# A change to a kernel

A Trainium2 kernel in raw Bass for eight cores. Each change is traced through the code before it is run; then its result is given, and at the end why.

## The inputs

From the reference program:

~~~python
kernel_name = 'mk_sandwich_d1_jaxref_2048_fb4429'
def setup_inputs(seed: int = 0):
    np.random.seed(seed)
    _w = jnp.asarray
    def _L0_attn_setup():
        import jax, jax.numpy as jnp
        import numpy as np
        DIM = 2048
        HEADS = 32
        WINDOW = 8
        B = 4
        N = 197
        def _local_mask(w, n):
            i = jnp.arange(n)[:, None]
            j = jnp.arange(n)[None, :]
            d = jnp.abs(i - j).astype(jnp.float32)
            in_win = (j >= i - w) & (j < i + w)
            return jnp.where(in_win, (w - d / 2.0) / w, 0.0)
        key = jax.random.key(seed)
        k1, k2, k3, k4 = jax.random.split(key, 4)
        x = jax.random.normal(k1, (B, N, DIM), dtype=jnp.float32)
        qkv_w = jax.random.normal(k2, (3 * DIM, DIM), dtype=jnp.float32) * 0.02
        proj_w = jax.random.normal(k3, (DIM, DIM), dtype=jnp.float32) * 0.02
        proj_b = jax.random.normal(k4, (DIM,), dtype=jnp.float32) * 0.02
        return {'x': x, 'qkv_w': qkv_w, 'proj_w': proj_w, 'proj_b': proj_b}
    _L0_attn_in = _L0_attn_setup()
    def _L0_ffn_setup():
        import jax, jax.numpy as jnp
        import numpy as np
        D_IN = 2048
        D_OUT = 2048
        EPS = 1e-05
        key = jax.random.key(seed)
        k_x, k_w = jax.random.split(key)
        x = jax.random.normal(k_x, (8, 2048, D_IN), dtype=jnp.float32)
        weight = jax.random.normal(k_w, (D_OUT, D_IN), dtype=jnp.float32)
        gamma = jnp.ones((D_OUT,), dtype=jnp.float32)
        beta = jnp.zeros((D_OUT,), dtype=jnp.float32)
        ln_weight = jnp.ones((D_IN,), dtype=jnp.float32)
        ln_bias = jnp.zeros((D_IN,), dtype=jnp.float32)
        return {'x': x, 'weight': weight, 'gamma': gamma, 'beta': beta, 'ln_weight': ln_weight, 'ln_bias': ln_bias}
    _L0_ffn_in = _L0_ffn_setup()
    _d = {
        "L0_attn_x": _L0_attn_in["x"],
        "L0_attn_qkv_w": _L0_attn_in["qkv_w"],
        "L0_attn_proj_w": _L0_attn_in["proj_w"],
        "L0_attn_proj_b": _L0_attn_in["proj_b"],
        "L0_ffn_weight": _L0_ffn_in["weight"],
        "L0_ffn_gamma": _L0_ffn_in["gamma"],
        "L0_ffn_beta": _L0_ffn_in["beta"],
        "L0_ffn_ln_weight": _L0_ffn_in["ln_weight"],
        "L0_ffn_ln_bias": _L0_ffn_in["ln_bias"],
    }
    _x0 = _d["L0_attn_x"]
    _d["L0_attn_x"] = jax.random.normal(jax.random.fold_in(jax.random.key(seed), 1), (1, 8192, 2048), dtype=_x0.dtype)
    del _x0
    return _d
~~~

## The kernel

This version passes the check below. Parts that the changes do not touch are left out, as marked.

~~~python
import numpy as np
import ml_dtypes
import concourse.bass as bass
import concourse.mybir as mybir
from concourse.bass_utils import run_bass_kernel_spmd
F32 = mybir.dt.float32
BF16 = mybir.dt.bfloat16
FP8 = mybir.dt.float8e4
U8 = mybir.dt.uint8
AF = mybir.ActivationFunctionType
ALU = mybir.AluOpType
AX = mybir.AxisListType
D = 2048
HD = 64
NCORES = 8
OWN = 1024
HALO = 8
NT = 8
TOK = OWN + 2 * HALO
KWIN = 144
KG = 347
SW = NT * KWIN
PSTEP = 5 * 128
NEG = -1.0e30
EPS = 1e-5
SEQ = 8192
NB = 512
HALFW = 8 * NB
FULLW = 16 * NB
VROW = 8 * 128
V_ITEMS = ([(0, vt) for vt in range(8)] + [(0, 8)] + [(1, vt) for vt in range(8)]
           + [(2, vt) for vt in range(8)] + [(2, 8)] + [(3, vt) for vt in range(8)])
STEPS = 64
LAG_S = 3
LAG_T = LAG_S + 3
QUERIES = 2 * KWIN
ACT_APPLIES = (0, 5, 7)
LEAD = 1
FFN0 = 1 + NT - LEAD
SLOTS = FFN0 + NT
NBANK = 6
HS = 1024
ATT_STRIPS = 27
class Count:
    def __init__(self, nc, name):
        self.sem = nc.alloc_semaphore(name)
        self.n = 0
    def on(self, inst):
        self.n += 1
        inst.then_inc(self.sem, 1)
        return self.n
def build_program():
    nc = bass.Bass("TRN2", target_bir_lowering=False)
    x_hbm = nc.dram_tensor("x_shard", [OWN + 2 * HALO, D], F32, kind="ExternalInput").ap()
    qk_strips = nc.dram_tensor("qk_strips", [32, 128, 16, 128], F32, kind="ExternalInput").ap()
    v_w = nc.dram_tensor("v_w", [4, 128, FULLW], F32, kind="ExternalInput").ap()
    proj_wt = nc.dram_tensor("proj_wt", [4, 128, FULLW], F32, kind="ExternalInput").ap()
    ffn_wt = nc.dram_tensor("ffn_wt", [D, D], F32, kind="ExternalInput").ap()
    bias_bc = nc.dram_tensor("bias_bc", [3, 128, D], F32, kind="ExternalInput").ap()
    lnwb_bc = nc.dram_tensor("lnwb_bc", [2, 128, D], BF16, kind="ExternalInput").ap()
    masks = nc.dram_tensor("masks", [2, 128, SW], BF16, kind="ExternalInput").ap()
    ident_in = nc.dram_tensor("ident", [128, 128], BF16, kind="ExternalInput").ap()
    y_hbm = nc.dram_tensor("y_scratch", [OWN, D], F32, kind="Internal").ap()
    sc_scr = nc.dram_tensor("sc_scr", [1], F32, kind="Internal").ap()
    out_hbm = nc.dram_tensor("out", [OWN, D], F32, kind="ExternalOutput").ap()
    def sem(name):
        return nc.alloc_semaphore(name)
    base = (nc.sbuf_base + 63) // 64 * 64
    at_small = base
# ... lines 70 to 72 left out
    at_lnT = at_wp + 32768
    at_v = at_lnT + 32 * TOK
    at_f = at_v + 16 * VROW * 2
    size_f = 69760
    nc.alloc_sbuf_tensor("arena", [128, at_f + size_f - nc.sbuf_base], U8)
    def place(name, cols, dtype, at, rows=128):
        return nc.alloc_sbuf_tensor_at(name, [rows, cols], dtype, offset=at)
    ident = place("identb", 128, BF16, at_small)
    rolled = place("rolledb", 128, BF16, at_small + 256)
    tst = place("tst", NT * 16, F32, at_small + 512)
    amaxc = place("amaxc", 32, F32, at_small + 1024)
    bnst = place("bnst", 9 * 24, F32, at_small + 1152)
# ... lines 85 to 103 left out
    VTOK = place("VTOK", 16 * VROW, BF16, at_v)
# ... lines 105 to 109 left out
    pstrip = place("pstrip", 2 * PSTEP, BF16, at_f + 49280)
    vhal = place("vhal", NB, F32, at_f + 60032, rows=64)
    QT = place("QT", 2 * OWN, BF16, at_f + 51840)
    tstrip = place("tstrip", 12 * KWIN, F32, at_f + 55936)
    ptbuf = place("ptbuf", 8 * 128, BF16, at_f + 62848)
    ptail = place("ptail", 2 * 64, BF16, at_f + 64896)
    maskm = place("maskm", SW, BF16, at_f + 65152)
    maskb = place("maskb", SW, BF16, at_f + 67456)
    lnw = place("lnw", D, BF16, at_f + 8192)
    lnb = place("lnb", D, BF16, at_f + 12288)
    ymid = place("ymid", D, F32, at_f + 49152)
# ... lines 121 to 128 left out
    attnT3 = attnT[:].rearrange("p (k c) -> p k c", c=OWN)
# ... lines 130 to 132 left out
    banks = [nc.alloc_psum_tensor(f"bank{i}", [128, NB], F32) for i in range(8)]
    vbanks = banks[0:4]
    tpx = [banks[4][:].bitcast(BF16), banks[5][:].bitcast(BF16)]
    qkbanks = banks[0:3]
    sbanks = banks[3:5]
    tbank = banks[5][:].bitcast(BF16)
    obank = banks[6]
    mbanks = [banks[7], banks[2], banks[0], banks[1], banks[3], banks[4]]
    tpe = [banks[5][:].bitcast(BF16), banks[6][:].bitcast(BF16)]
    ident_in_sem = sem("ident_in")
    consts = sem("consts")
    var_ready = sem("x_var_ready")
    padded = sem("padded")
# ... lines 146 to 160 left out
    def xs(u):
        slot = (u - 1) % 5
        if u == 0:
            return xhalo[:]
        return xbuf[:, slot * D:(slot + 1) * D] if slot < 3 else (xbuf3 if slot == 3 else xbuf4)[:]
    def x_rows(u):
        return 2 * HALO if u == 0 else 128
    def x_applied(u):
        count = len([i for i in range(u + 1) if (i in ACT_APPLIES) == (u in ACT_APPLIES)])
        return (applied_s if u in ACT_APPLIES else applied_v), count
    def ls(u):
        return lnbf[:, u % 2 * D:(u % 2 + 1) * D]
    def mvc(u, i, n=1):
        return mv[:, 4 * u + i:4 * u + i + n]
    def x_evac(u, half):
        src = tpx[half].rearrange("p (k c) -> p k c", c=128)
        parts = [(0, 0, 8), (8, 8 + OWN, 8)] if u == 0 else [(0, 8 + 128 * (u - 1), 128)]
        return [(lnT3[:, half * 8:(half + 1) * 8, do:do + wd], src[:, :, so:so + wd]) for so, do, wd in parts]
    def v_evac(n):
        ng, vt = V_ITEMS[n]
        return (VTOK4[:, 4 * ng:4 * ng + 4, vt, :], vbanks[n % 4][:].rearrange("p (h c) -> p h c", c=128))
    def v_end(ng, b, h2):
        p0 = 32 * (2 * (b % 2) + h2)
        return Vt4[p0:p0 + 16, 4 * ng:4 * ng + 4, b // 2, 64 * h2:64 * h2 + 64]
    def v_by_dve(n):
        return V_ITEMS[n][1] == 8 or n % 2 == 0
    def v_evacuated(n):
        count = len([i for i in range(n + 1) if v_by_dve(i) == v_by_dve(n)])
        return (v_evv if v_by_dve(n) else v_evs), count
# ... lines 190 to 202 left out
    exped = sem("exped")
    recip = sem("recip")
    normed = sem("normed")
    p_tr = sem("p_transposed")
    p_ev = sem("p_evacuated")
    o_mm = sem("o_mm")
    o_evv = sem("o_evacuated_v")
    o_evs = sem("o_evacuated_s")
    fw_in = [sem("f_w_in0"), sem("f_w_in1")]
    signed = sem("f_signed")
    amaxed = sem("f_amaxed")
    def step(g):
        return 0 <= g < STEPS
    def wslot(n):
        return wbf[:, (n % 4) * D:(n % 4 + 1) * D]
    def qt(ph):
        return QT[:, (ph % 2) * OWN:(ph % 2 + 1) * OWN]
    def ktz(ph):
        return KTz[:, (ph % 2) * 2 * TOK:(ph % 2 + 1) * 2 * TOK].rearrange("p (h c) -> p h c", c=TOK)
    def ts(g):
        return tstrip[:, (g % 3) * 4 * KWIN:(g % 3 + 1) * 4 * KWIN]
    def ts3(g):
        return ts(g).rearrange("p (u c) -> p u c", c=KWIN)
    def pu(g):
        return pstrip[:, (g % 2) * PSTEP:(g % 2) * PSTEP + 512].rearrange("p (u c) -> p u c", c=128)
    def p_ends(g):
        return pstrip[:, (g % 2) * PSTEP + 512:(g % 2 + 1) * PSTEP]
    def pt(g):
        return ptbuf[:, (g % 2) * 512:(g % 2 + 1) * 512]
    def pt_end(g, i):
        return ptail[64 * i:64 * i + 64, (g % 2) * 64 + 32 * i:(g % 2) * 64 + 32 * i + 32].rearrange(
            "p (h c) -> p h c", c=16)
    def window(mask_, g, i):
        b = 2 * (g % 4) + i
        return mask_[:, b * KWIN:(b + 1) * KWIN][:, None, :].broadcast_to([128, 2, KWIN])
    def neg_max(g):
        return soft[:, (g % 4) * 12:(g % 4) * 12 + 4]
    def total(g):
        return soft[:, (g % 4) * 12 + 4:(g % 4) * 12 + 8]
    def rtotal(g):
        return soft[:, (g % 4) * 12 + 8:(g % 4) * 12 + 12]
    def done_groups(G, half):
        return [n for n in range(5 * STEPS // 4) if step(G) and (16 * n + 15) // 10 == 2 * G + half]
    def o_out(g, h2):
        ph, i = divmod(g, 4)
        return (attnT[h2 * 64:h2 * 64 + 64, ph * OWN + 256 * i:ph * OWN + 256 * i + 256]
                .rearrange("p (b c) -> p b c", c=128),
                obank[h2 * 64:h2 * 64 + 64, :].rearrange("p (b h c) -> p b h c", h=2, c=128)[:, :, h2, :])
    def fw_strip(i):
        return ffn_wt[(i // 2) * 128:(i // 2 + 1) * 128, (i % 2) * HS:(i % 2 + 1) * HS]
    def fw_slot(i):
        return fwstage[:, (i % 2) * HS:(i % 2 + 1) * HS]
    def fw_sign(i):
        return Wf[:, (i // 2) * 2 * VROW + (i % 2) * HS:(i // 2) * 2 * VROW + (i % 2 + 1) * HS]
    def att_strip(G):
        kc, odd = divmod(G - 11, 4)
        i = 2 * kc + odd // 2
        return i if kc >= 0 and odd % 2 == 0 and i < ATT_STRIPS else None
    lead = [("p", t_, ng) for t_, ng in ((0, 0), (0, 1), (1, 0), (1, 1), (2, 0), (2, 1), (0, 2), (0, 3))]
    rest = [("p", t_, ng) for t_ in range(LEAD, NT) for ng in range(4) if ("p", t_, ng) not in lead]
    ffn = [("f", t_, ng) for t_ in range(NT) for ng in range(4)]
    order = lead + rest + ffn
    gidx = {g: i for i, g in enumerate(order)}
    early = [(i, kc) for i in range(4) for kc in range(14)]
    wp_in = [sem(f"p_w_in{ng}") for ng in range(4)]
    projb_in = sem("projb_in")
    lnp_in = [sem("lnw_in"), sem("lnb_in")]
# ... lines 270 to 281 left out
    y_out = sem("t_y_out")
    y_sq = sem("t_y_sq")
    xn_made = sem("t_xn_made")
    half_tr = sem("t_half_transposed")
    tev_v = sem("t_tr_evac_v")
    tev_s = sem("t_tr_evac_s")
    col_max = sem("t_col_max")
    all_max = sem("t_all_max")
    max_out = sem("t_max_out")
    max_in = sem("t_max_in")
    y_in = [sem("t_y_in0"), sem("t_y_in1")]
# ... lines 293 to 302 left out
    out_made = sem("t_out_made")
# ... lines 304 to 306 left out
    def sc(t_, i, n=1):
        return tst[:, t_ * 16 + i:t_ * 16 + i + n]
    def at(t_):
        return abuf[:, (t_ % 3) * D:(t_ % 3 + 1) * D]
    def xb(t_):
        return xnb[:, (t_ % 2) * D:(t_ % 2 + 1) * D]
    def ft(t_):
        return fbuf[:, (t_ % 3) * D:(t_ % 3 + 1) * D]
    def yt(t_):
        return ybuf[:, (t_ % 2) * D:(t_ % 2 + 1) * D]
    def bank(i):
        return mbanks[i % NBANK][:]
    def halfT(t_, half):
        return (attnT3[:, half * 8:(half + 1) * 8, 128 * t_:128 * t_ + 128],
                tpe[half].rearrange("p (k c) -> p k c", c=128))
    def block(ap, ng):
        return ap[:, ng * NB:(ng + 1) * NB]
    def tail_strips(s):
        return range(ATT_STRIPS + 3 * (s - 1), min(32, ATT_STRIPS + 3 * s)) if s >= 1 else range(0)
    def job(j):
        return 0 <= j < NT
    def turned(s):
        return s - 3 if job(s - 3) else None
    with nc.Block() as blk:
        @blk.sync
        def _(q):
            q.dma_start(out=xhalo[0:8, :], in_=x_hbm[0:8, :]).then_inc(x_in[0], 16)
            q.dma_start(out=xhalo[8:16, :], in_=x_hbm[OWN + HALO:OWN + 2 * HALO, :]).then_inc(x_in[0], 16)
            q.dma_start(out=ident[:], in_=ident_in).then_inc(ident_in_sem, 16)
            q.wait_ge(*x_applied(7))
            q.wait_ge(*x_applied(8))
            q.dma_start(out=maskm[:], in_=masks[0]).then_inc(mask_in[0], 16)
            q.dma_start(out=maskb[:], in_=masks[1]).then_inc(mask_in[1], 16)
            q.dma_start(out=projb[:], in_=bias_bc[0]).then_inc(projb_in, 16)
            for i in range(32):
                if i >= 2:
                    q.wait_ge(signed, i - 1)
                    q.wait_ge(amaxed, i - 1)
                q.dma_start(out=fw_slot(i), in_=fw_strip(i)).then_inc(fw_in[i % 2], 16)
            q.wait_ge(all_max, 1)
            q.dma_start(out=sc_scr[None, :], in_=srow[:]).then_inc(max_out, 16)
            q.wait_ge(max_out, 16)
            q.dma_start(out=scalev[:], in_=sc_scr[None, :].to_broadcast((128, 1))).then_inc(max_in, 16)
            q.wait_ge(bank_mm, gidx[("p", NT - 1, 3)] + 1)
            q.dma_start(out=gam[:], in_=bias_bc[1]).then_inc(gb_in[0], 16)
            q.dma_start(out=bet[:], in_=bias_bc[2]).then_inc(gb_in[1], 16)
            for t_ in range(NT):
                q.wait_ge(y_out, 16 * (t_ + 1))
                if t_ >= 2:
                    q.wait_ge(out_made, t_ - 1)
                q.dma_start(out=yt(t_), in_=y_hbm[128 * t_:128 * t_ + 128, :]).then_inc(y_in[t_ % 2], 16)
            for ng in range(4):
                q.wait_ge(out_made, NT + ng)
                q.dma_start(out=block(out_hbm[OWN - 128:OWN, :], ng), in_=block(ft(NT - 1), ng)).then_inc(last_out, 16)
            q.wait_ge(last_out, 64)
        @blk.gpsimd
        def _(g_):
            def load_x(u):
                if u >= 6:
                    g_.wait_ge(*x_applied(u - 5))
                g_.dma_start(out=xs(u), in_=x_hbm[HALO + 128 * (u - 1):HALO + 128 * u, :]).then_inc(x_in[u], 16)
            def load_quarter(i):
                c0 = i * 4 * NB
                g_.dma_start(out=vwbf[:, c0:c0 + 4 * NB], in_=v_w[0][:, c0:c0 + 4 * NB]).then_inc(vq_in[i], 16)
            def load_v(ng):
                g_.dma_start(out=vwbf[:, (ng % 2) * FULLW:(ng % 2 + 1) * FULLW], in_=v_w[ng]
                             ).then_inc(vw_in[ng - 1], 16)
            def load_strip(n):
                if n >= 4:
                    g_.wait_ge(group_mm, 5 * (n // 2 - 1))
                g_.dma_start(out=wslot(n), in_=qk_strips[n // 2 + 16 * (n % 2)].rearrange("p k c -> p (k c)")
                             ).then_inc(qk_in[n % 4], 16)
            def load_proj(ng):
                g_.dma_start(out=Wp[:, ng * FULLW:(ng + 1) * FULLW], in_=proj_wt[ng]).then_inc(wp_in[ng], 16)
            def bias(g, i):
                g_.wait_ge(masked, 2 * g + i + 1)
                g_.tensor_add(ts3(g)[:, 2 * i:2 * i + 2, :], ts3(g)[:, 2 * i:2 * i + 2, :],
                              window(maskb, g, i)).then_inc(biased, 1)
# ... lines 385 to 420 left out
            for G in range(STEPS + LAG_T):
# ... lines 422 to 424 left out
                if G == STEPS:
                    g_.wait_ge(group_mm, 5 * STEPS // 4)
                    load_proj(2)
                    load_proj(3)
# ... lines 429 to 431 left out
                if step(r_):
                    g_.wait_ge(recip, r_ + 1)
                    if r_ >= 2:
                        g_.wait_ge(p_tr, r_ - 1)
                    g_.tensor_mul(p_ends(r_).rearrange("p (u c) -> p u c", c=32)[:, :, 0:16], ts3(r_)[:, :, 128:KWIN],
                                  rtotal(r_)[:, :, None].broadcast_to([128, 4, 16]))
                    g_.tensor_mul(pu(r_), ts3(r_)[:, :, 0:128],
                                  rtotal(r_)[:, :, None].broadcast_to([128, 4, 128])).then_inc(normed, 1)
                if step(g):
                    bias(g, 0)
# ... lines 442 to 462 left out
        def _(t):
# ... lines 464 to 474 left out
            def v_bank_free(n):
                if n >= 4:
                    t.wait_ge(*v_evacuated(n - 4))
            def v_part(n, i):
                v_tile(n, 4 * i, 4 * i + 4)
            def v_tile(n, k0, k1):
                ng, vt = V_ITEMS[n]
                if k0 == 0:
                    if vt == 0 and ng:
                        t.wait_ge(vw_in[ng - 1], 16)
                    t.wait_ge(tx_v, min(vt + 1, 8) + 1)
                    t.wait_ge(tx_s, min(vt + 1, 8) + 1)
                    v_bank_free(n)
                if n == 0:
                    t.wait_ge(vq_in[k0 // 4], 16)
                for kc in range(k0, k1):
                    last = t.matmul(vbanks[n % 4][:], lnT[:, kc * TOK + 128 * vt:kc * TOK + 128 * vt + 128],
                                    vwbf[:, (ng % 2) * FULLW + kc * NB:(ng % 2) * FULLW + (kc + 1) * NB],
                                    start=(kc == 0), stop=(kc == 15))
                if k1 == 16:
                    last.then_inc(tile_mm, 1)
            def v_halos(n):
                ng = V_ITEMS[n][0]
                t.wait_ge(vw_in[ng], 16)
                t.wait_ge(tx_v, 9)
                t.wait_ge(tx_s, 9)
                v_bank_free(n)
                for k8 in range(8):
                    for q in range(4):
                        kc = q // 2 * 8 + k8
                        last = t.matmul(vbanks[n % 4][32 * q:32 * q + 2 * HALO, :],
                                        lnT[:, kc * TOK + OWN:kc * TOK + OWN + 2 * HALO],
                                        vwbf[:, (q % 2) * FULLW + kc * NB:(q % 2) * FULLW + (kc + 1) * NB],
                                        start=(k8 == 0), stop=(k8 == 7))
                last.then_inc(tile_mm, 1)
            def qk(n0, n1):
                for n in range(n0, n1):
                    gg, kc = divmod(n, 16)
                    ph, gi = divmod(gg, 5)
                    is_k, c0, wd = groups[gi]
                    if kc == 0:
                        if gi < 2:
                            t.wait_ge(qk_in[(2 * ph + gi) % 4], 16 * ((2 * ph + gi) // 4 + 1))
                        if gg < 3:
                            t.wait_ge(*v_evacuated([32, 33, 30][gg]))
                        else:
                            p0, g0 = divmod(gg - 3, 5)
                            if groups[g0][0]:
                                t.wait_ge(k_evv, 3 * p0 + k_through[g0])
                                t.wait_ge(k_evs, 3 * p0 + k_through[g0])
                            else:
                                t.wait_ge(q_ev, 2 * p0 + q_through[g0])
                    last = t.matmul(qkbanks[gg % 3][:, 0:wd],
                                    wslot(2 * ph + is_k)[:, kc * 128:(kc + 1) * 128],
                                    lnT[:, kc * TOK + c0:kc * TOK + c0 + wd],
                                    start=(kc == 0), stop=(kc == 15))
                    if kc == 15:
                        last.then_inc(group_mm, 1)
            def scores(g, i):
                ph, b = g // 4, 2 * (g % 4) + i
                t.wait_ge(q_ev, 2 * ph + b // 4 + 1)
                t.wait_ge(k_evv, 3 * ph + (128 * b + KWIN - 1) // KG + 1)
                t.wait_ge(k_evs, 3 * ph + (128 * b + KWIN - 1) // KG + 1)
                if 2 * g + i >= 2:
                    t.wait_ge(masked, 2 * g + i - 1)
                elif i == 0:
                    t.wait_ge(*v_evacuated(31))
                t.matmul(sbanks[i][:, 0:QUERIES], qt(ph)[:, 128 * b:128 * b + 128],
                         ktz(ph)[:, :, 128 * b:128 * b + KWIN], start=True, stop=True).then_inc(score_mm, 1)
            def transposes(g):
                t.wait_ge(normed, g + 1)
                if g:
                    t.wait_ge(p_ev, g)
                for u in range(4):
                    t.transpose(tbank[:, u * 128:u * 128 + 128], pu(g)[:, u, :], ident[:])
                last = t.transpose(tbank[:, 512:640], p_ends(g), rolled[:])
                last.then_inc(p_tr, 1)
            def values(g):
                ph = g // 4
                t.wait_ge(p_ev, g + 1)
                if g == 0:
                    t.wait_ge(vt_made, 56)
                else:
                    t.wait_ge(o_evv, g)
                    t.wait_ge(o_evs, g)
                for i in range(2):
                    t.matmul(obank[:, i * 256:i * 256 + 256], VTOK4[:, ph, 2 * (g % 4) + i, :],
                             pt(g)[:, i * 256:i * 256 + 256], start=(i == 0), stop=False)
                last = t.matmul(obank[:].rearrange("p (u c) -> p u c", c=128)[:, :, 112:128], Vt4[:, ph, g % 4, :],
                                ptail[:, (g % 2) * 64:(g % 2) * 64 + 64], start=False, stop=True)
                last.then_inc(o_mm, 1)
            def tail_mm(i, k0, k1):
                stage, t_, ng = order[i]
                for kc in range(k0, k1):
                    if i < 4 and kc in (0, 14, 15):
                        t.wait_ge(o_evv, 4 * max(kc + 1, 14))
                        t.wait_ge(o_evs, 4 * max(kc + 1, 14))
                    if kc == 0:
                        if stage == "p" and t_ < 3:
                            t.wait_ge(wp_in[ng], 16)
                        if i >= NBANK:
                            t.wait_ge(evacd, i - NBANK + 1)
                        elif i == 1 or i == 3:
                            t.wait_ge(k_evv, 45 + k_through[i + 1])
                            t.wait_ge(k_evs, 45 + k_through[i + 1])
                        elif i == 2:
                            t.wait_ge(q_ev, 32)
                        elif i >= 4:
                            t.wait_ge(masked, 2 * STEPS + i - 5)
                    rhs = (Wp[:, (ng * 16 + kc) * NB:(ng * 16 + kc + 1) * NB] if stage == "p"
                           else Wf[:, kc * 2 * VROW + ng * NB:kc * 2 * VROW + (ng + 1) * NB])
                    last = t.matmul(bank(i), attnT[:, kc * OWN + 128 * t_:kc * OWN + 128 * t_ + 128], rhs,
                                    start=(kc == 0), stop=(kc == 15))
                if k1 == 16:
                    last.then_inc(bank_mm, 1)
            t.wait_ge(ident_in_sem, 16)
            x_transposes(0)
            x_transposes(1)
# ... lines 593 to 630 left out
                    v_halos(n)
                else:
                    v_tile(n, 0, 16)
            t.wait_ge(padded, 4)
            for G in range(STEPS + LAG_T):
                g, h = G - LAG_S, G - LAG_T
                def between(part):
                    if step(G):
                        qk(20 * G + 5 * part, 20 * G + 5 * part + 5)
                    else:
                        p = 4 * (G - STEPS) + part
                        for i, kc in early[p * 56 // (4 * LAG_T):(p + 1) * 56 // (4 * LAG_T)]:
                            tail_mm(i, kc, kc + 1)
                if step(h):
                    transposes(h)
                between(0)
                if step(g):
                    scores(g, 0)
# ... lines 649 to 652 left out
                between(3)
                if step(h):
                    values(h)
            for i in range(4):
                tail_mm(i, 14, 16)
            for i in range(4, len(lead)):
                tail_mm(i, 0, 16)
            for s_ in range(1, SLOTS):
                stage, t_ = ("p", s_ - 1 + LEAD) if s_ < FFN0 else ("f", s_ - FFN0)
                if s_ == FFN0:
                    t.wait_ge(signed, 32)
                if stage == "f":
                    t.wait_ge(tev_v, t_ + 1)
                    t.wait_ge(tev_s, t_ + 1)
                for ng in range(4):
                    if gidx[(stage, t_, ng)] >= len(lead):
                        tail_mm(gidx[(stage, t_, ng)], 0, 16)
                    j = turned(s_)
                    if ng == 0 and j is not None:
                        t.wait_ge(xn_made, j + 1)
                        for half in range(2):
                            if j:
                                t.wait_ge(tev_v if half == 0 else tev_s, j)
                            for k8 in range(8):
                                kc = half * 8 + k8
                                last = t.transpose(tpe[half][:, k8 * 128:(k8 + 1) * 128],
                                                   xb(j)[:, kc * 128:(kc + 1) * 128], ident[:])
                            last.then_inc(half_tr, 1)
        @blk.scalar
        def _(s):
            def x_copy(u):
                s.wait_ge(half_tx, 2 * u + 2)
                for dst, src in x_evac(u, 1):
                    last = s.copy(dst, src)
                last.then_inc(tx_s, 1)
            def v_copy(n):
                s.wait_ge(tile_mm, n + 1)
                if V_ITEMS[n][1] == 8:
                    if n > 8:
                        s.wait_ge(*v_evacuated(8))
                    for i in range(2):
                        s.copy(vhal[32 * i:32 * i + 2 * HALO, :],
                               vbanks[n % 4][64 + 32 * i:64 + 32 * i + 2 * HALO, :]).then_inc(v_half, 1)
                    return
                dst, src = v_evac(n)
                s.copy(dst, src).then_inc(v_evs, 1)
            def k_copy(gg):
                ph, gi = divmod(gg, 5)
                is_k, c0, wd = groups[gi]
                if is_k:
                    s.wait_ge(group_mm, gg + 1)
                    if ph >= 2:
                        s.wait_ge(score_mm, 8 * (ph - 1))
                    s.copy(ktz(ph)[64:128, 1, c0:c0 + wd], qkbanks[gg % 3][64:128, 0:wd]).then_inc(k_evs, 1)
            def sign(i):
                if i < ATT_STRIPS:
                    s.wait_ge(o_mm, 4 * (i // 2 + 1))
                s.wait_ge(fw_in[i % 2], 16 * (i // 2 + 1))
                s.activation(fw_sign(i), fw_slot(i), AF.Sign, saturate=False).then_inc(signed, 1)
            def rstd(dst, src, n, ready, eps, scale=1.0):
                s.wait_ge(ready, n)
                s.wait_ge(s_own.sem, s_own.on(s.activation(dst, src, AF.Ln, bias=eps[:], scale=scale)))
                return s.activation(dst, dst, AF.Exp, scale=-0.5)
            def x_rstd(u):
                rstd(mvc(u, 2), mvc(u, 1), u + 1, var_ready, epsv).then_inc(rstd_ready, 1)
            def x_apply(u):
                rows = x_rows(u)
                s.wait_ge(var_ready, u + 1)
                s.wait_ge(s_own.sem, s_own.on(s.activation(mvc(u, 2)[0:rows], mvc(u, 1)[0:rows], AF.Ln,
                                                          bias=epsv[0:rows, :])))
                s.wait_ge(s_own.sem, s_own.on(s.activation(mvc(u, 2)[0:rows], mvc(u, 2)[0:rows], AF.Exp, scale=-0.5)))
                s.wait_ge(s_own.sem, s_own.on(s.activation(mvc(u, 3)[0:rows], mvc(u, 0)[0:rows], AF.Identity,
                                                          scale=mvc(u, 2)[0:rows])))
                if u >= 2:
                    s.wait_ge(half_tx, 2 * (u - 2) + 2)
                s.activation(ls(u)[0:rows, :], xs(u), AF.Identity, scale=mvc(u, 2)[0:rows],
                             bias=mvc(u, 3)[0:rows]).then_inc(applied_s, 1)
# ... lines 730 to 756 left out
            for G in range(STEPS + LAG_T + 1):
                m, h, o = G - LAG_S - 1, G - LAG_T, G - LAG_T - 1
                if step(h):
                    s.wait_ge(p_tr, h + 1)
                    if h >= 2:
                        s.wait_ge(o_mm, h - 1)
                    s.copy(pt(h), tbank[:, 0:512])
                    for i in range(2):
                        last = s.copy(pt_end(h, i), tbank[64 * i:64 * i + 64, 512:528][:, None, :].broadcast_to([64, 2, 16]))
                    last.then_inc(p_ev, 1)
                if step(o):
                    s.wait_ge(o_mm, o + 1)
                    dst, src = o_out(o, 1)
                    s.copy(dst, src).then_inc(o_evs, 1)
                for gg in done_groups(G - 1, 1):
                    k_copy(gg)
                if step(m):
                    s.wait_ge(maxed, m + 1)
                    for u in range(4):
                        last = s.activation(ts3(m)[:, u, :], ts3(m)[:, u, :], AF.Exp, bias=neg_max(m)[:, u:u + 1],
                                            accum_out=total(m)[:, u:u + 1])
                    last.then_inc(exped, 1)
                for gg in done_groups(G, 0):
                    k_copy(gg)
                if att_strip(G) is not None:
                    sign(att_strip(G))
            for s_ in range(1, SLOTS + 1):
                todo = list(tail_strips(s_))
# ... lines 785 to 824 left out
                    for ng in (2, 3):
                        s.activation(block(ft(u), ng), block(ft(u), ng), AF.Identity,
                                     bias=fin[:, 13:14]).then_inc(last_centred, 1)
                if turned(s_) is not None:
                    s.wait_ge(half_tr, 2 * turned(s_) + 2)
                    dst, src = halfT(turned(s_), 1)
                    s.copy(dst, src).then_inc(tev_s, 1)
                if job(j):
                    s.wait_ge(y_made, j + 1)
                    s.wait_ge(a_sq, j + 1)
# ... lines 835 to 839 left out
        def _(v):
            def then(inst):
                v.wait_ge(v_own.sem, v_own.on(inst))
# ... lines 843 to 854 left out
            def x_apply(u):
                if u >= 2:
                    v.wait_ge(half_tx, 2 * (u - 2) + 2)
                v.wait_ge(rstd_ready, len([i for i in range(u + 1) if i not in ACT_APPLIES]))
                v.tensor_scalar(ls(u), xs(u), mvc(u, 0), mvc(u, 2), ALU.subtract, ALU.mult).then_inc(applied_v, 1)
            def x_copy(u):
                v.wait_ge(half_tx, 2 * u + 1)
                for dst, src in x_evac(u, 0):
                    last = v.tensor_copy(dst, src)
                last.then_inc(tx_v, 1)
            def v_copy(n):
                ng, vt = V_ITEMS[n]
                v.wait_ge(tile_mm, n + 1)
                if vt == 8:
                    v.wait_ge(vt_clear, 1)
                    for i in range(2):
                        v.wait_ge(v_half, 2 * (n // 16) + i + 1)
                        rows = slice(32 * i, 32 * i + 2 * HALO)
                        for h2 in range(2):
                            cols = slice(64 * h2, 64 * h2 + 64)
                            last = v.tensor_add(v_end(ng + i, 7, h2),
                                                vbanks[n % 4][rows, :].rearrange("p (h c) -> p h c", c=128)[:, :, cols],
                                                vhal[rows, :].rearrange("p (h c) -> p h c", c=128)[:, :, cols])
                    last.then_inc(v_evv, 1)
                    return
                dst, src = v_evac(n)
                v.tensor_copy(dst, src).then_inc(v_evv, 1)
# ... lines 882 to 897 left out
            def amax(i):
                v.wait_ge(fw_in[i % 2], 16 * (i // 2 + 1))
                v.reduce_max(amaxc[:, i:i + 1], fw_slot(i), axis=AX.X,
                             apply_absolute_value=True).then_inc(amaxed, 1)
# ... lines 902 to 928 left out
            x_copy(7)
            x_apply(8)
            x_copy(8)
            v.wait_ge(ident_in_sem, 16)
            v.tensor_copy(rolled[:, 0:16], ident[:, 112:128])
            v.tensor_copy(rolled[:, 16:128], ident[:, 0:112]).then_inc(padded, 1)
            v_copy(6)
            v.memset(KTz[:], 0.0).then_inc(padded, 1)
            v.memset(pstrip[:], 0.0).then_inc(padded, 1)
            v.memset(ptail[:], 0.0).then_inc(padded, 1)
            for n in range(8, len(V_ITEMS)):
                if v_by_dve(n):
                    v_copy(n)
            v.wait_ge(padded, 4)
            v.wait_ge(mask_in[0], 16)
            for G in range(STEPS + LAG_T + 1):
                g, m, r_, h = G - LAG_S, G - LAG_S - 1, G - LAG_S - 2, G - LAG_T - 1
                if step(r_):
                    v.wait_ge(exped, r_ + 1)
                    v.reciprocal(rtotal(r_), total(r_)).then_inc(recip, 1)
                for gg in done_groups(G - 1, 1):
                    qk_copy(gg)
                if step(h):
                    v.wait_ge(o_mm, h + 1)
                    dst, src = o_out(h, 0)
                    v.tensor_copy(dst, src).then_inc(o_evv, 1)
                if step(g):
                    mask(g, 0)
# ... lines 957 to 988 left out
            for s_ in range(1, SLOTS + 1):
                j, c, u, p = s_ - 1, s_ - 2, s_ - FFN0, s_ - FFN0 - 1
                def take(ng):
                    if s_ < FFN0:
                        if ng == 0 and s_ >= 3:
                            v.wait_ge(y_out, 16 * (s_ - 2))
                        if ("p", s_, ng) not in lead:
                            evac(s_, ng)
                    elif s_ < SLOTS:
                        evac_ffn(u, ng)
                    if u == NT - 1:
                        v.wait_ge(evacd, gidx[("f", u, ng)] + 1)
                        v.scalar_tensor_tensor(block(ft(u), ng), block(ft(u), ng), 1.0, block(bet, ng), ALU.mult, ALU.add,
                                               accum_out=fin[:, ng:ng + 1]).then_inc(last_made, 1)
                if s_ == 3:
                    v.wait_ge(amaxed, 32)
                    v.reduce_max(colmax[:], amaxc[:, 0:32], axis=AX.X).then_inc(col_max, 1)
                if job(c):
                    v.wait_ge(y_sq, c + 1)
                    then(v.scalar_tensor_tensor(ymid[:], at(c), sc(c, 11), lnw[:], ALU.subtract, ALU.mult))
                    v.wait_ge(y_rstd, c + 1)
                    if c >= 2:
                        v.wait_ge(half_tr, 2 * (c - 2) + 2)
                    v.scalar_tensor_tensor(xb(c), ymid[:], sc(c, 12), lnb[:], ALU.mult, ALU.add).then_inc(xn_made, 1)
                if s_ == FFN0:
                    v.wait_ge(max_in, 16)
# ... lines 1015 to 1061 left out
                    v.wait_ge(f_rstd, p + 1)
                    then(v.tensor_mul(sc(p, 15), sc(p, 15), sc(p, 14)))
                    v.tensor_scalar(sc(p, 15), sc(p, 15), sc(p, 8), -1.0, ALU.add, ALU.mult).then_inc(f_bias, 1)
                if turned(s_) is not None:
                    v.wait_ge(half_tr, 2 * turned(s_) + 1)
                    dst, src = halfT(turned(s_), 0)
                    v.tensor_copy(dst, src).then_inc(tev_v, 1)
                take(1)
                take(2)
                if job(j):
                    v.wait_ge(y_made, j + 1)
                    stats_of(sc(j, 9), sc(j, 10), sc(j, 11), sc(j, 12), y_sq, j + 1, y_var)
                if job(p):
                    v.wait_ge(y_in[p % 2], 16 * (p // 2 + 1))
                    v.wait_ge(f_normed, p + 1)
                    v.tensor_add(ft(p), ft(p), yt(p)).then_inc(out_made, 1)
                take(3)
                if 0 <= u < NT - 1:
# ... lines 1080 to 1083 left out
_NC_CACHE = {}
def column_blocks(w):
    return np.ascontiguousarray(w.T.reshape(16, 128, 4, NB).transpose(2, 1, 0, 3).reshape(4, 128, FULLW))
# ... lines 1087 to 1107 left out
    ident = np.eye(128, dtype=bf)
# ... lines 1109 to 1149 left out
~~~

## The check

Each version is built for the chip and then run in the instruction-level simulator with its race detector on. The run must end, and the outputs must be finite and agree with the reference within bounds. A version can fail by a data race, a semaphore race, a deadlock, NaN or inf, wrong values, a read of memory that it has not written, or a refusal by the build. The simulator fills memory that was never written with NaN and refuses most reads of bytes that still belong to an earlier tile.

## Change 1, to the kernel above

~~~diff
--- before.py
+++ after.py
@@ -32,13 +32,13 @@
            + [(2, vt) for vt in range(8)] + [(2, 8)] + [(3, vt) for vt in range(8)])
 STEPS = 64
 LAG_S = 3
-LAG_T = LAG_S + 3
+LAG_T = LAG_S + 4
 QUERIES = 2 * KWIN
 ACT_APPLIES = (0, 5, 7)
 LEAD = 1
 FFN0 = 1 + NT - LEAD
 SLOTS = FFN0 + NT
-NBANK = 6
+NBANK = 8
 HS = 1024
 ATT_STRIPS = 27
 class Count:
@@ -73,12 +73,11 @@
     at_lnT = at_wp + 32768
     at_v = at_lnT + 32 * TOK
     at_f = at_v + 16 * VROW * 2
-    size_f = 69760
+    size_f = 70272
     nc.alloc_sbuf_tensor("arena", [128, at_f + size_f - nc.sbuf_base], U8)
     def place(name, cols, dtype, at, rows=128):
         return nc.alloc_sbuf_tensor_at(name, [rows, cols], dtype, offset=at)
     ident = place("identb", 128, BF16, at_small)
-    rolled = place("rolledb", 128, BF16, at_small + 256)
     tst = place("tst", NT * 16, F32, at_small + 512)
     amaxc = place("amaxc", 32, F32, at_small + 1024)
     bnst = place("bnst", 9 * 24, F32, at_small + 1152)
@@ -111,10 +110,10 @@
     vhal = place("vhal", NB, F32, at_f + 60032, rows=64)
     QT = place("QT", 2 * OWN, BF16, at_f + 51840)
     tstrip = place("tstrip", 12 * KWIN, F32, at_f + 55936)
-    ptbuf = place("ptbuf", 8 * 128, BF16, at_f + 62848)
-    ptail = place("ptail", 2 * 64, BF16, at_f + 64896)
-    maskm = place("maskm", SW, BF16, at_f + 65152)
-    maskb = place("maskb", SW, BF16, at_f + 67456)
+    ptbuf = place("ptbuf", 2 * PSTEP, BF16, at_f + 62848)
+    ptail = place("ptail", 2 * 64, BF16, at_f + 65408)
+    maskm = place("maskm", SW, BF16, at_f + 65664)
+    maskb = place("maskb", SW, BF16, at_f + 67968)
     lnw = place("lnw", D, BF16, at_f + 8192)
     lnb = place("lnb", D, BF16, at_f + 12288)
     ymid = place("ymid", D, F32, at_f + 49152)
@@ -135,10 +134,8 @@
     tpx = [banks[4][:].bitcast(BF16), banks[5][:].bitcast(BF16)]
     qkbanks = banks[0:3]
     sbanks = banks[3:5]
-    tbank = banks[5][:].bitcast(BF16)
     obank = banks[6]
-    mbanks = [banks[7], banks[2], banks[0], banks[1], banks[3], banks[4]]
-    tpe = [banks[5][:].bitcast(BF16), banks[6][:].bitcast(BF16)]
+    mbanks = [banks[7], banks[2], banks[0], banks[1], banks[3], banks[4], banks[5], banks[6]]
     ident_in_sem = sem("ident_in")
     consts = sem("consts")
     var_ready = sem("x_var_ready")
@@ -227,8 +224,10 @@
         return pstrip[:, (g % 2) * PSTEP:(g % 2) * PSTEP + 512].rearrange("p (u c) -> p u c", c=128)
     def p_ends(g):
         return pstrip[:, (g % 2) * PSTEP + 512:(g % 2 + 1) * PSTEP]
+    def p_all(g):
+        return pstrip[:, (g % 2) * PSTEP:(g % 2 + 1) * PSTEP]
     def pt(g):
-        return ptbuf[:, (g % 2) * 512:(g % 2 + 1) * 512]
+        return ptbuf[:, (g % 2) * PSTEP:(g % 2 + 1) * PSTEP]
     def pt_end(g, i):
         return ptail[64 * i:64 * i + 64, (g % 2) * 64 + 32 * i:(g % 2) * 64 + 32 * i + 32].rearrange(
             "p (h c) -> p h c", c=16)
@@ -263,7 +262,7 @@
     ffn = [("f", t_, ng) for t_ in range(NT) for ng in range(4)]
     order = lead + rest + ffn
     gidx = {g: i for i, g in enumerate(order)}
-    early = [(i, kc) for i in range(4) for kc in range(14)]
+    early = [(i, kc) for i in range(6) for kc in range(14)]
     wp_in = [sem(f"p_w_in{ng}") for ng in range(4)]
     projb_in = sem("projb_in")
     lnp_in = [sem("lnw_in"), sem("lnb_in")]
@@ -282,9 +281,7 @@
     y_out = sem("t_y_out")
     y_sq = sem("t_y_sq")
     xn_made = sem("t_xn_made")
-    half_tr = sem("t_half_transposed")
-    tev_v = sem("t_tr_evac_v")
-    tev_s = sem("t_tr_evac_s")
+    xn_tr = sem("t_xn_transposed")
     col_max = sem("t_col_max")
     all_max = sem("t_all_max")
     max_out = sem("t_max_out")
@@ -316,17 +313,12 @@
         return ybuf[:, (t_ % 2) * D:(t_ % 2 + 1) * D]
     def bank(i):
         return mbanks[i % NBANK][:]
-    def halfT(t_, half):
-        return (attnT3[:, half * 8:(half + 1) * 8, 128 * t_:128 * t_ + 128],
-                tpe[half].rearrange("p (k c) -> p k c", c=128))
     def block(ap, ng):
         return ap[:, ng * NB:(ng + 1) * NB]
     def tail_strips(s):
         return range(ATT_STRIPS + 3 * (s - 1), min(32, ATT_STRIPS + 3 * s)) if s >= 1 else range(0)
     def job(j):
         return 0 <= j < NT
-    def turned(s):
-        return s - 3 if job(s - 3) else None
     with nc.Block() as blk:
         @blk.sync
         def _(q):
@@ -338,23 +330,42 @@
             q.dma_start(out=maskm[:], in_=masks[0]).then_inc(mask_in[0], 16)
             q.dma_start(out=maskb[:], in_=masks[1]).then_inc(mask_in[1], 16)
             q.dma_start(out=projb[:], in_=bias_bc[0]).then_inc(projb_in, 16)
-            for i in range(32):
-                if i >= 2:
-                    q.wait_ge(signed, i - 1)
-                    q.wait_ge(amaxed, i - 1)
+            for i in range(2):
                 q.dma_start(out=fw_slot(i), in_=fw_strip(i)).then_inc(fw_in[i % 2], 16)
+            for g in range(STEPS):
+                q.wait_ge(normed, g + 1)
+                if g >= 2:
+                    q.wait_ge(o_mm, g - 1)
+                q.dma_start_transpose(out=pt(g).rearrange("p (u c) -> p u c", c=128), in_=p_all(g)).then_inc(p_tr, 16)
+            for i in range(ATT_STRIPS + 2, 32):
+                q.wait_ge(signed, i - 1)
+                q.wait_ge(amaxed, i - 1)
+                q.dma_start(out=fw_slot(i), in_=fw_strip(i)).then_inc(fw_in[i % 2], 16)
+            def turn(j):
+                q.wait_ge(xn_made, j + 1)
+                q.dma_start_transpose(out=attnT3[:, :, 128 * j:128 * j + 128], in_=xb(j)).then_inc(xn_tr, 16)
+            def load_y(t_):
+                q.wait_ge(y_out, 16 * (t_ + 1))
+                if t_ >= 2:
+                    q.wait_ge(out_made, t_ - 1)
+                q.dma_start(out=yt(t_), in_=y_hbm[128 * t_:128 * t_ + 128, :]).then_inc(y_in[t_ % 2], 16)
+            turn(0)
+            turn(1)
             q.wait_ge(all_max, 1)
             q.dma_start(out=sc_scr[None, :], in_=srow[:]).then_inc(max_out, 16)
             q.wait_ge(max_out, 16)
             q.dma_start(out=scalev[:], in_=sc_scr[None, :].to_broadcast((128, 1))).then_inc(max_in, 16)
+            for j in range(2, 6):
+                turn(j)
             q.wait_ge(bank_mm, gidx[("p", NT - 1, 3)] + 1)
             q.dma_start(out=gam[:], in_=bias_bc[1]).then_inc(gb_in[0], 16)
             q.dma_start(out=bet[:], in_=bias_bc[2]).then_inc(gb_in[1], 16)
-            for t_ in range(NT):
-                q.wait_ge(y_out, 16 * (t_ + 1))
-                if t_ >= 2:
-                    q.wait_ge(out_made, t_ - 1)
-                q.dma_start(out=yt(t_), in_=y_hbm[128 * t_:128 * t_ + 128, :]).then_inc(y_in[t_ % 2], 16)
+            load_y(0)
+            load_y(1)
+            turn(6)
+            turn(7)
+            for t_ in range(2, NT):
+                load_y(t_)
             for ng in range(4):
                 q.wait_ge(out_made, NT + ng)
                 q.dma_start(out=block(out_hbm[OWN - 128:OWN, :], ng), in_=block(ft(NT - 1), ng)).then_inc(last_out, 16)
@@ -432,7 +443,7 @@
                 if step(r_):
                     g_.wait_ge(recip, r_ + 1)
                     if r_ >= 2:
-                        g_.wait_ge(p_tr, r_ - 1)
+                        g_.wait_ge(p_tr, 16 * (r_ - 1))
                     g_.tensor_mul(p_ends(r_).rearrange("p (u c) -> p u c", c=32)[:, :, 0:16], ts3(r_)[:, :, 128:KWIN],
                                   rtotal(r_)[:, :, None].broadcast_to([128, 4, 16]))
                     g_.tensor_mul(pu(r_), ts3(r_)[:, :, 0:128],
@@ -541,14 +552,6 @@
                     t.wait_ge(*v_evacuated(31))
                 t.matmul(sbanks[i][:, 0:QUERIES], qt(ph)[:, 128 * b:128 * b + 128],
                          ktz(ph)[:, :, 128 * b:128 * b + KWIN], start=True, stop=True).then_inc(score_mm, 1)
-            def transposes(g):
-                t.wait_ge(normed, g + 1)
-                if g:
-                    t.wait_ge(p_ev, g)
-                for u in range(4):
-                    t.transpose(tbank[:, u * 128:u * 128 + 128], pu(g)[:, u, :], ident[:])
-                last = t.transpose(tbank[:, 512:640], p_ends(g), rolled[:])
-                last.then_inc(p_tr, 1)
             def values(g):
                 ph = g // 4
                 t.wait_ge(p_ev, g + 1)
@@ -566,7 +569,7 @@
             def tail_mm(i, k0, k1):
                 stage, t_, ng = order[i]
                 for kc in range(k0, k1):
-                    if i < 4 and kc in (0, 14, 15):
+                    if i < 6 and kc in (0, 14, 15):
                         t.wait_ge(o_evv, 4 * max(kc + 1, 14))
                         t.wait_ge(o_evs, 4 * max(kc + 1, 14))
                     if kc == 0:
@@ -579,7 +582,10 @@
                             t.wait_ge(k_evs, 45 + k_through[i + 1])
                         elif i == 2:
                             t.wait_ge(q_ev, 32)
-                        elif i >= 4:
+                        elif i == 7:
+                            t.wait_ge(o_evv, STEPS)
+                            t.wait_ge(o_evs, STEPS)
+                        elif i == 4 or i == 5:
                             t.wait_ge(masked, 2 * STEPS + i - 5)
                     rhs = (Wp[:, (ng * 16 + kc) * NB:(ng * 16 + kc + 1) * NB] if stage == "p"
                            else Wf[:, kc * 2 * VROW + ng * NB:kc * 2 * VROW + (ng + 1) * NB])
@@ -631,7 +637,7 @@
                     v_halos(n)
                 else:
                     v_tile(n, 0, 16)
-            t.wait_ge(padded, 4)
+            t.wait_ge(padded, 3)
             for G in range(STEPS + LAG_T):
                 g, h = G - LAG_S, G - LAG_T
                 def between(part):
@@ -639,10 +645,8 @@
                         qk(20 * G + 5 * part, 20 * G + 5 * part + 5)
                     else:
                         p = 4 * (G - STEPS) + part
-                        for i, kc in early[p * 56 // (4 * LAG_T):(p + 1) * 56 // (4 * LAG_T)]:
+                        for i, kc in early[p * 84 // (4 * LAG_T):(p + 1) * 84 // (4 * LAG_T)]:
                             tail_mm(i, kc, kc + 1)
-                if step(h):
-                    transposes(h)
                 between(0)
                 if step(g):
                     scores(g, 0)
@@ -653,31 +657,19 @@
                 between(3)
                 if step(h):
                     values(h)
-            for i in range(4):
+            for i in range(6):
                 tail_mm(i, 14, 16)
-            for i in range(4, len(lead)):
+            for i in range(6, len(lead)):
                 tail_mm(i, 0, 16)
             for s_ in range(1, SLOTS):
                 stage, t_ = ("p", s_ - 1 + LEAD) if s_ < FFN0 else ("f", s_ - FFN0)
                 if s_ == FFN0:
                     t.wait_ge(signed, 32)
                 if stage == "f":
-                    t.wait_ge(tev_v, t_ + 1)
-                    t.wait_ge(tev_s, t_ + 1)
+                    t.wait_ge(xn_tr, 16 * (t_ + 1))
                 for ng in range(4):
                     if gidx[(stage, t_, ng)] >= len(lead):
                         tail_mm(gidx[(stage, t_, ng)], 0, 16)
-                    j = turned(s_)
-                    if ng == 0 and j is not None:
-                        t.wait_ge(xn_made, j + 1)
-                        for half in range(2):
-                            if j:
-                                t.wait_ge(tev_v if half == 0 else tev_s, j)
-                            for k8 in range(8):
-                                kc = half * 8 + k8
-                                last = t.transpose(tpe[half][:, k8 * 128:(k8 + 1) * 128],
-                                                   xb(j)[:, kc * 128:(kc + 1) * 128], ident[:])
-                            last.then_inc(half_tr, 1)
         @blk.scalar
         def _(s):
             def x_copy(u):
@@ -757,12 +749,11 @@
             for G in range(STEPS + LAG_T + 1):
                 m, h, o = G - LAG_S - 1, G - LAG_T, G - LAG_T - 1
                 if step(h):
-                    s.wait_ge(p_tr, h + 1)
+                    s.wait_ge(p_tr, 16 * (h + 1))
                     if h >= 2:
                         s.wait_ge(o_mm, h - 1)
-                    s.copy(pt(h), tbank[:, 0:512])
                     for i in range(2):
-                        last = s.copy(pt_end(h, i), tbank[64 * i:64 * i + 64, 512:528][:, None, :].broadcast_to([64, 2, 16]))
+                        last = s.copy(pt_end(h, i), pt(h)[64 * i:64 * i + 64, 624:640][:, None, :].broadcast_to([64, 2, 16]))
                     last.then_inc(p_ev, 1)
                 if step(o):
                     s.wait_ge(o_mm, o + 1)
@@ -778,6 +769,11 @@
                     last.then_inc(exped, 1)
                 for gg in done_groups(G, 0):
                     k_copy(gg)
+                if att_strip(G - 1) is not None:
+                    i = att_strip(G - 1) + 2
+                    s.wait_ge(amaxed, i - 1)
+                    s.wait_ge(signed, i - 1)
+                    s.dma_start(out=fw_slot(i), in_=fw_strip(i)).then_inc(fw_in[i % 2], 16)
                 if att_strip(G) is not None:
                     sign(att_strip(G))
             for s_ in range(1, SLOTS + 1):
@@ -825,10 +821,6 @@
                     for ng in (2, 3):
                         s.activation(block(ft(u), ng), block(ft(u), ng), AF.Identity,
                                      bias=fin[:, 13:14]).then_inc(last_centred, 1)
-                if turned(s_) is not None:
-                    s.wait_ge(half_tr, 2 * turned(s_) + 2)
-                    dst, src = halfT(turned(s_), 1)
-                    s.copy(dst, src).then_inc(tev_s, 1)
                 if job(j):
                     s.wait_ge(y_made, j + 1)
                     s.wait_ge(a_sq, j + 1)
@@ -929,9 +921,6 @@
             x_copy(7)
             x_apply(8)
             x_copy(8)
-            v.wait_ge(ident_in_sem, 16)
-            v.tensor_copy(rolled[:, 0:16], ident[:, 112:128])
-            v.tensor_copy(rolled[:, 16:128], ident[:, 0:112]).then_inc(padded, 1)
             v_copy(6)
             v.memset(KTz[:], 0.0).then_inc(padded, 1)
             v.memset(pstrip[:], 0.0).then_inc(padded, 1)
@@ -939,7 +928,7 @@
             for n in range(8, len(V_ITEMS)):
                 if v_by_dve(n):
                     v_copy(n)
-            v.wait_ge(padded, 4)
+            v.wait_ge(padded, 3)
             v.wait_ge(mask_in[0], 16)
             for G in range(STEPS + LAG_T + 1):
                 g, m, r_, h = G - LAG_S, G - LAG_S - 1, G - LAG_S - 2, G - LAG_T - 1
@@ -1008,7 +997,7 @@
                     then(v.scalar_tensor_tensor(ymid[:], at(c), sc(c, 11), lnw[:], ALU.subtract, ALU.mult))
                     v.wait_ge(y_rstd, c + 1)
                     if c >= 2:
-                        v.wait_ge(half_tr, 2 * (c - 2) + 2)
+                        v.wait_ge(xn_tr, 16 * (c - 1))
                     v.scalar_tensor_tensor(xb(c), ymid[:], sc(c, 12), lnb[:], ALU.mult, ALU.add).then_inc(xn_made, 1)
                 if s_ == FFN0:
                     v.wait_ge(max_in, 16)
@@ -1062,10 +1051,6 @@
                     v.wait_ge(f_rstd, p + 1)
                     then(v.tensor_mul(sc(p, 15), sc(p, 15), sc(p, 14)))
                     v.tensor_scalar(sc(p, 15), sc(p, 15), sc(p, 8), -1.0, ALU.add, ALU.mult).then_inc(f_bias, 1)
-                if turned(s_) is not None:
-                    v.wait_ge(half_tr, 2 * turned(s_) + 1)
-                    dst, src = halfT(turned(s_), 0)
-                    v.tensor_copy(dst, src).then_inc(tev_v, 1)
                 take(1)
                 take(2)
                 if job(j):
~~~

### Trace

1. Hunks, in the diff's order.
   - Constants: `LAG_T` 6→7, `NBANK` 6→8.
   - Space: `size_f` +512, `rolled` gone, `ptbuf` becomes two 640-column slots, and `ptail`, `maskm` and `maskb` move up.
   - PSUM: `tbank` and `tpe` are gone; `mbanks` gains banks 5 and 6.
   - Helpers: `p_all` is new, `pt` is 640 wide, and `early` covers 6 groups.
   - Semaphores: `xn_tr` replaces `half_tr`/`tev_v`/`tev_s`; `p_tr` now rises by 16.
   - sync: 64 DMA transposes pstrip→ptbuf, 8 transposes xb→attnT, and reordered strip and y loads.
   - gpsimd: the `p_tr` wait is scaled by 16.
   - tensor: both transpose blocks are gone, and there are new waits for i = 4..7.
   - scalar: `pt_end` reads ptbuf, and the engine issues strips 2..28.
   - vector: the `rolled` copies are gone, `padded` is 3, and there is an `xn_tr` wait.

2. Layout. ptbuf takes 2·640·2 = 2560 bytes, 62848..65408. ptail takes 256, to 65664. maskm takes 2304, to 67968, and maskb to 70272 = `size_f`. These tile exactly. The `at_` lines and some placements are left out, so the full total cannot be formed; growth is 512 bytes.

3. Is the end block still right without `rolled`? Formerly `rolled[:, 0:16] = ident[:, 112:128]`, so columns 0:16 of the fifth transpose held queries 112..127. An unrolled transpose keeps them at 112..127 of block 4, which is 512+112 = 624..640. `pt(h)[64 * i:64 * i + 64, 624:640]` matches. `values` uses columns 0..511 of pt, blocks 0..3. Values agree.

4. Legality of the transpose: 2-byte dtype, 128 partitions, SBUF destination, issued from SP. The ptbuf slot stride is 1280 bytes, a multiple of 32. These fit the constraints in the Trainium skill's "DMA: Bandwidth & Descriptors". All transposes come from SP, so there is one transposing stream; scalar issues only plain DMAs. Closed.

5. Are pstrip's zero columns written before transpose 0 reads 640 columns? Vector memsets pstrip, waits `padded` 3, and only later increments `recip`; gpsimd waits on `recip`, then increments `normed`, and sync waits on `normed`. Ordered. Three `padded` increments remain (KTz, pstrip, ptail), matching the new 3.

6. ptbuf reuse. Transpose g writes slot g%2 after `o_mm >= g-1`, so values(g-2) is finished. Its `pt_end` reads preceded `p_ev`, on which those values waited. Closed, provided that `p_ev` really implies arrival.

7. Does `p_tr` tell which transpose has landed? Every transpose adds 16 to one semaphore. Scalar waits `p_tr, 16 * (h + 1)`; gpsimd waits `p_tr, 16 * (r_ - 1)`. What holds back transpose g+1? `normed >= g+2` and `o_mm >= g`.
   - `o_mm >= g` comes from values(g-1), which needs `p_ev >= g`, hence `p_tr >= 16g`: transposes 0..g-1 only.
   - `normed >= g+2` comes from gpsimd at r_ = g+1, which waits `p_tr >= 16g`: again transposes 0..g-1 only.
   - Neither needs transpose g.

   First trip: transpose 0 is issued after normed 1. Transpose 1 needs only normed 2; gpsimd at r_=1 has no `p_tr` wait, and g=1 has no `o_mm` wait. Both can be in flight while scalar waits for 16 at h=0. Middle trip, g=30: transpose 31 needs `p_tr` 480, and transpose 30 may be outstanding while scalar waits for 496. Last trip: transpose 63 can be issued on `p_tr` 992, beside transpose 62, whose wait is 1008.

8. Does queue order close it? Both are on SP's queue, but the same page of the Trainium skill says that completion is not FIFO per issuing engine, and that with two DMAs in flight on one semaphore the wait for 16·(k+1) can pass before DMA k has landed. So scalar's wait for 16 can be met partly or wholly by transpose 1. The pattern is real. The printed loads that overlap use separate semaphores: `fw_in[i % 2]`, `qk_in[n % 4]`, `y_in[t_ % 2]`. `y_out` is a single semaphore, but its issuing lines are left out.

9. Consequence: scalar may read pt(0), or gpsimd may overwrite pstrip slot 0 at r_=2 (wait 16), before transpose 0 has finished. The root is the ambiguous wait.

10. `xn_tr` likewise. `turn(j)` waits `xn_made, j + 1`; vector makes xb(c) after `xn_tr >= 16(c-1)`, which covers turns 0..c-2. Turns c-1 and c may overlap, while tensor waits `xn_tr, 16 * (t_ + 1)`. For c=1 there is no wait at all, so turns 0 and 1 can overlap. Same defect.

11. Banks. i=4,5 use banks 3,4 after masked 127 and 128, the last score reads. i=6 uses bank 5, whose last users are the early x transposes, whose copies tensor already waited for through `tx_v`/`tx_s` 9. i=7 uses obank after `o_evv`/`o_evs` 64. i≥8 waits `evacd` i-7. `evac` is left out. Early: 84 pieces over 28 parts, three each; group 4 starts at p=18, G=68, after scores(63) at G=66. kc 14 and 15 come after values(63). Closed.

12. Strips. Scalar issues 2..28 at G-1 = 11..63 and sync issues 29..31. Strip i waits signed and amaxed i-1, so the parity semaphores keep one load each in flight. Sign 26 at G=63 needs o_mm 56, values(55), at G=62. No cycle appears; the `amax` call sites are left out.

13. Deadlock on sync? Turns 0 and 1 need xn_made 2 (vector slot 3), after `amaxed` 32, whose strips were issued before. Turns 2..5 need xn_made 6 at slot 7, before gam/bet are needed at slot 8. Turn 7 needs xn_made 8 at slot 9, before load_y(2)'s out_made 1. No cycle.

14. Weighing: values, layout, banks and progress hold. The steady two-deep overlap of transposes on the single `p_tr`, met at the first h, is the first fault, with `xn_tr` second; data hazards on ptbuf and pstrip follow from it. Forecast: a semaphore race report on `p_tr`. The remaining doubt is whether the detector treats same-queue DMAs as ordered.

Verdict before the run: it fails with a semaphore race (chance of passing: 22 in 100).

### Result

The version failed with a semaphore race.

~~~text
SemaphoreRace: Activation (I-5693) waits for semaphore $149 p_transposed >= 16, which can be met by SP (I-105) (incremented it to 16) and also by SP (I-107) (incremented it to 32): on hardware the wait may pass after either.
~~~

## Trying a fix

Step 7 found it: SP's I-105 and I-107 are transposes 0 and 1, and Activation's I-5693 is scalar's h=0 wait for 16. A repair must count each ptbuf slot's transposes apart; step 10's `xn_tr` has the same slip and needs it too.

~~~diff
--- before.py
+++ after.py
@@ -201,5 +201,5 @@
     recip = sem("recip")
     normed = sem("normed")
-    p_tr = sem("p_transposed")
+    p_tr = [sem("p_transposed0"), sem("p_transposed1")]
     p_ev = sem("p_evacuated")
     o_mm = sem("o_mm")
@@ -282,5 +282,5 @@
     y_sq = sem("t_y_sq")
     xn_made = sem("t_xn_made")
-    xn_tr = sem("t_xn_transposed")
+    xn_tr = [sem("t_xn_transposed0"), sem("t_xn_transposed1")]
     col_max = sem("t_col_max")
     all_max = sem("t_all_max")
@@ -337,5 +337,5 @@
                 if g >= 2:
                     q.wait_ge(o_mm, g - 1)
-                q.dma_start_transpose(out=pt(g).rearrange("p (u c) -> p u c", c=128), in_=p_all(g)).then_inc(p_tr, 16)
+                q.dma_start_transpose(out=pt(g).rearrange("p (u c) -> p u c", c=128), in_=p_all(g)).then_inc(p_tr[g % 2], 16)
             for i in range(ATT_STRIPS + 2, 32):
                 q.wait_ge(signed, i - 1)
@@ -344,5 +344,5 @@
             def turn(j):
                 q.wait_ge(xn_made, j + 1)
-                q.dma_start_transpose(out=attnT3[:, :, 128 * j:128 * j + 128], in_=xb(j)).then_inc(xn_tr, 16)
+                q.dma_start_transpose(out=attnT3[:, :, 128 * j:128 * j + 128], in_=xb(j)).then_inc(xn_tr[j % 2], 16)
             def load_y(t_):
                 q.wait_ge(y_out, 16 * (t_ + 1))
@@ -444,5 +444,5 @@
                     g_.wait_ge(recip, r_ + 1)
                     if r_ >= 2:
-                        g_.wait_ge(p_tr, 16 * (r_ - 1))
+                        g_.wait_ge(p_tr[r_ % 2], 16 * (r_ // 2))
                     g_.tensor_mul(p_ends(r_).rearrange("p (u c) -> p u c", c=32)[:, :, 0:16], ts3(r_)[:, :, 128:KWIN],
                                   rtotal(r_)[:, :, None].broadcast_to([128, 4, 16]))
@@ -667,5 +667,5 @@
                     t.wait_ge(signed, 32)
                 if stage == "f":
-                    t.wait_ge(xn_tr, 16 * (t_ + 1))
+                    t.wait_ge(xn_tr[t_ % 2], 16 * (t_ // 2 + 1))
                 for ng in range(4):
                     if gidx[(stage, t_, ng)] >= len(lead):
@@ -750,5 +750,5 @@
                 m, h, o = G - LAG_S - 1, G - LAG_T, G - LAG_T - 1
                 if step(h):
-                    s.wait_ge(p_tr, 16 * (h + 1))
+                    s.wait_ge(p_tr[h % 2], 16 * (h // 2 + 1))
                     if h >= 2:
                         s.wait_ge(o_mm, h - 1)
@@ -998,5 +998,5 @@
                     v.wait_ge(y_rstd, c + 1)
                     if c >= 2:
-                        v.wait_ge(xn_tr, 16 * (c - 1))
+                        v.wait_ge(xn_tr[c % 2], 16 * (c // 2))
                     v.scalar_tensor_tensor(xb(c), ymid[:], sc(c, 12), lnb[:], ALU.mult, ALU.add).then_inc(xn_made, 1)
                 if s_ == FFN0:
~~~

Transpose g+2 needs `normed` g+3, which gpsimd gives only after waiting for transpose g, so each `p_tr` semaphore has one transpose in flight. Vector's wait before xb(c) does the same for `xn_tr`. The counts end at 512 and 64, and two semaphores more are allocated. The remaining risk is a second fault hidden by the first, in left-out lines or in the scalar-issued strips; the printed orders found none. Chance of passing: 80 in 100.

The patched version passed the check.

The pass confirms that the pairs end the race report, without showing that a chip is safe, since the patched version was not run on one. The patch cures the fault without adding order: each pair still admits two transposes in flight, one per slot. No run tested the `xn_tr` lines alone, so that part is not proven separately. The forecast's counts, 512 and 64, recount correctly, and every printed wait on `p_tr` and `xn_tr` is converted. The "must" before the patch is too strict: holding each transpose back until the one before it has landed would also make a single count plain, at the price of the overlap.

## Why change 1 failed

The deciding rule is the Trainium skill's "DMA: Bandwidth & Descriptors": completion is not FIFO per issuing engine, and two DMAs in flight on one semaphore can fill each other's count. In the first kernel TensorE made the `pstrip` transposes, and each step's after step 0 waited `t.wait_ge(p_ev, g)`, so only one step's increment of `p_tr` was outstanding. On a chip, scalar could copy stale `ptbuf` bytes, or gpsimd could overwrite `pstrip` early (not run).

The trace in hindsight. The trace's forecast was right, by the right cause. Steps 7 and 8 decided it; 480, 496, 992 and 1008 recount correctly.

Step 1 is false in "new waits for i = 4..7": i = 6 gains none and loses its `evacd` 1 wait, as step 11 in effect finds. Step 8 is false in "The printed loads that overlap use separate semaphores": both `xhalo` loads raise `x_in[0]`. Its "wholly" is a guess; early completions filling part of the count suffice.

Step 10's `xn_tr` fault is not in the message; the patched version removes it with `xn_tr[j % 2]`, which vector's wait for turn c-2 before xb(c) makes sufficient. The result settles step 14's doubt for this wait: the increments of these two same-queue transposes were not taken as ordered. The pass supports steps 12 and 13 in the simulator, which lean partly on left-out lines.

To carry over. When an engine's transposes become DMA transposes on a semaphore that several steps share, check whether DMA g+1 can be issued before a wait has established that DMA g landed; if so, give each in-flight slot its own semaphore and recount every waiter.
